# A change to a kernel

A Trainium2 kernel in raw Bass for eight cores. Each change is traced through the code before it is run; then its result is given, and at the end why.

## The inputs

From the reference program:

~~~python
kernel_name = 'mk_prb_d1_jaxref_1024_3e473a'
def setup_inputs(seed: int = 0):
    np.random.seed(seed)
    _w = jnp.asarray
    def _L0_attn_setup():
        import jax, jax.numpy as jnp
        import numpy as np
        B, N, D = (8, 2048, 1024)
        key = jax.random.key(seed)
        k1, k2, k3, k4 = jax.random.split(key, 4)
        data = jax.random.normal(k1, (B, N, D), dtype=jnp.float32)
        W1 = jax.random.normal(k2, (1, D), dtype=jnp.float32) * 0.02
        b1 = jnp.zeros((D,), dtype=jnp.float32)
        W2 = jax.random.normal(k3, (2 * D, D), dtype=jnp.float32) * 0.02
        return {'data': data, 'W1': W1, 'b1': b1, 'W2': W2}
    _L0_attn_in = _L0_attn_setup()
    def _L0_ffn_setup():
        import jax, jax.numpy as jnp
        import numpy as np
        D_MODEL, D_FF, RANK = (1024, 4096, 256)
        B, S = (4, 4096)
        key = jax.random.key(seed)
        ks = jax.random.split(key, 7)
        return {'x': jax.random.normal(ks[0], (B, S, D_MODEL), dtype=jnp.float32), 'U1': jax.random.normal(ks[1], (D_MODEL, RANK), dtype=jnp.float32) * 0.02, 'V1': jax.random.normal(ks[2], (RANK, D_FF), dtype=jnp.float32) * 0.02, 'b1': jnp.zeros((D_FF,), dtype=jnp.float32), 'U2': jax.random.normal(ks[3], (D_FF, RANK), dtype=jnp.float32) * 0.02, 'V2': jax.random.normal(ks[4], (RANK, D_MODEL), dtype=jnp.float32) * 0.02, 'b2': jnp.zeros((D_MODEL,), dtype=jnp.float32)}
    _L0_ffn_in = _L0_ffn_setup()
    _d = {
        "L0_attn_data": _L0_attn_in["data"],
        "L0_attn_W1": _L0_attn_in["W1"],
        "L0_attn_b1": _L0_attn_in["b1"],
        "L0_attn_W2": _L0_attn_in["W2"],
        "L0_ffn_U1": _L0_ffn_in["U1"],
        "L0_ffn_V1": _L0_ffn_in["V1"],
        "L0_ffn_b1": _L0_ffn_in["b1"],
        "L0_ffn_U2": _L0_ffn_in["U2"],
        "L0_ffn_V2": _L0_ffn_in["V2"],
        "L0_ffn_b2": _L0_ffn_in["b2"],
    }
    _x0 = _d["L0_attn_data"]
    _d["L0_attn_data"] = jax.random.normal(jax.random.fold_in(jax.random.key(seed), 1), (16, 2048, 1024), dtype=_x0.dtype)
    del _x0
    return _d
~~~

## The kernel

This version passes the check below.

~~~python
import numpy as np
import ml_dtypes
import concourse.bass as bass
import concourse.mybir as mybir
from contextlib import ExitStack
from concourse.bass_utils import run_bass_kernel_spmd
from concourse.alu_op_type import AluOpType
F32 = mybir.dt.float32
BF16 = mybir.dt.bfloat16
I32 = mybir.dt.int32
AFT = mybir.ActivationFunctionType
AX = mybir.AxisListType
MUL, ADD, SUB, MAX, MIN = (AluOpType.mult, AluOpType.add, AluOpType.subtract,
                           AluOpType.max, AluOpType.min)
NB = 2
SEQ = 2048
D = 1024
DC = 8
NT = 4
LAG = 3
ZCAP = 30.0
BATCHES = ((0, 2), (2, 4), (4, 8), (8, 12), (12, 16))
def ring_table():
    order = []
    for b in range(NB):
        order += [("sim", b, i, k) for i in range(16) for k in range(i // 4 + 1)]
        order += [("P", b, t, rc) for t in range(NT) for rc in range(2)]
        for t in range(NT):
            order += [("H", b, t, fc) for fc in range(32)]
            order += [("out", b, i, h) for i in range(4 * t, 4 * t + 4) for h in range(2)]
    at, freed, before = {}, [0] * 4, [None] * 4
    for n, key in enumerate(order):
        bank = n % 4
        at[key] = (bank, n // 4 + 1, before[bank])
        if key[0] == "out":
            _, b, i, h = key
            before[bank] = ("out", 2 * (16 * b + i) + h + 1)
        else:
            freed[bank] += 1
            before[bank] = ("s_free", freed[bank])
    return at
def chunk_numbers():
    at, n = {}, 0
    for b in range(NB):
        for i in range(16):
            for k in range(i // 4 + 1):
                at[b, i, k] = n
                n += 1
    return at
def build_program():
    nc = bass.Bass("TRN2", target_bir_lowering=False)
    es = ExitStack()
    x = nc.dram_tensor("x", [NB, SEQ, D], F32, kind="ExternalInput")
    W1 = nc.dram_tensor("W1", [128, 8], F32, kind="ExternalInput")
    b1 = nc.dram_tensor("b1", [128, 8], F32, kind="ExternalInput")
    W2 = nc.dram_tensor("W2", [2 * D, D], F32, kind="ExternalInput")
    U1 = nc.dram_tensor("U1", [D, 256], F32, kind="ExternalInput")
    V1 = nc.dram_tensor("V1", [256, 4096], F32, kind="ExternalInput")
    fb1 = nc.dram_tensor("fb1", [128, 32], F32, kind="ExternalInput")
    U2 = nc.dram_tensor("U2", [4096, 256], F32, kind="ExternalInput")
    V2 = nc.dram_tensor("V2", [256, D], F32, kind="ExternalInput")
    b2 = nc.dram_tensor("b2", [1, D], F32, kind="ExternalInput")
    idb = nc.dram_tensor("idb", [128, 128], BF16, kind="ExternalInput")
    out = nc.dram_tensor("out", [NB, SEQ, D], F32, kind="ExternalOutput")
    def sb(name, shape, dt=F32):
        return es.enter_context(nc.sbuf_tensor(name, shape, dt))
    def ps(name, shape, dt=F32):
        return es.enter_context(nc.psum_tensor(name, shape, dt))
    def sem(name):
        return es.enter_context(nc.semaphore("sem_" + name))
    w2sb = sb("w2sb", [128, 16 * 1024], BF16)
    u1sb = sb("u1sb", [128, 8 * 256], BF16)
    v1sb = sb("v1sb", [128, 2 * 4096], BF16)
    u2sb = sb("u2sb", [128, 32 * 256], BF16)
    v2sb = sb("v2sb", [128, 2 * 1024], BF16)
    xT = [sb(f"xT{i}", [128, 8 * 512], BF16) for i in range(5)]
    stage = sb("stage", [128, 12 * 1024])
    cf = [sb(f"cf{i}", [128, 8 * 512], BF16) for i in range(2)]
    xntok = [sb(f"xntok{i}", [128, 1024], BF16) for i in range(2)]
    hb = sb("hb", [128, 4 * 512], BF16)
    pT = [sb(f"pT{i}", [128, 2 * 512], BF16) for i in range(4)]
    b2b = sb("b2b", [128, 1024])
    bc = sb("bc", [128, 2048])
    identbf = sb("identbf", [128, 128], BF16)
    onesf = sb("onesf", [128, 128])
    w1c = sb("w1c", [128, 8])
    b1c = sb("b1c", [128, 8])
    fb1c = sb("fb1c", [128, 32])
    bnout = sb("bnout", [128, 4 * 12])
    mv = [sb(f"mv{i}", [128, 16 * 2]) for i in range(2)]
    a2 = sb("a2", [128, 32])
    i2 = sb("i2", [128, 32])
    y2 = sb("y2", [128, 32])
    t2 = sb("t2", [128, 32])
    nr = [sb(f"nr{i}", [128, 32]) for i in range(2)]
    biasn = [sb(f"biasn{i}", [128, 16]) for i in range(2)]
    rs3 = [sb(f"rs3{i}", [128, 16 * 3], BF16) for i in range(2)]
    cpart = sb("cpart", [128, 64])
    csum = sb("csum", [128, 16])
    cd = sb("cd", [128, 16])
    c3 = sb("c3", [128, 16 * 3], BF16)
    tiny = sb("tiny", [128, 2])
    hbf = [hb[:, i * 512:(i + 1) * 512] for i in range(4)]
    qT = hb[:, 0:1024]
    crows = hb[:, 1024:2048].bitcast(F32)
    slots = [stage[:, i * 1024:(i + 1) * 1024] for i in range(12)]
    z32 = [stage[:, (6 + 2 * h) * 1024:(8 + 2 * h) * 1024] for h in range(2)]
    zb = stage[:, 10 * 1024:12 * 1024].bitcast(BF16)
    sbank = [ps(f"s{i}", [128, 512]) for i in range(4)]
    qbank = [ps(f"q{i}", [128, 512]) for i in range(2)]
    tbank = [ps(f"tb{i}", [128, 512]) for i in range(2)]
    tbf = [t[:, :].bitcast(BF16) for t in tbank]
    const_in = sem("const_in")
    b2_in = sem("b2_in")
    x_full = [sem(f"x_full{i}") for i in range(12)]
    u1_in = sem("u1_in")
    v1_in = sem("v1_in")
    u2_in = sem("u2_in")
    w2_in = sem("w2_in")
    v2_in = sem("v2_in")
    set_done = sem("set_done")
    bn_done = [sem(f"bn_done{i}") for i in range(2)]
    v_col = sem("v_col")
    pre_sqrt = sem("pre_sqrt")
    sqrt_done = sem("sqrt_done")
    stat_done = [sem(f"stat_done{i}") for i in range(2)]
    r_split = [sem(f"r_split{i}") for i in range(2)]
    rb_full = sem("rb_full")
    rb_copied = sem("rb_copied")
    xn_full = [sem(f"xn_full{i}") for i in range(2)]
    tb_full = [sem(f"tb_full{i}") for i in range(2)]
    tb_free = [sem(f"tb_free{i}") for i in range(2)]
    s_full = [sem(f"s_full{i}") for i in range(4)]
    s_free = [sem(f"s_free{i}") for i in range(4)]
    c_split = sem("c_split")
    strips_full = sem("strips_full")
    strip0_copied = sem("strip0_copied")
    strips_copied = sem("strips_copied")
    cb_full = [sem(f"cb_full{i}") for i in range(2)]
    cb_copied = [sem(f"cb_copied{i}") for i in range(2)]
    z_ready = sem("z_ready")
    exp_done = sem("exp_done")
    ln_done = sem("ln_done")
    cf_done = sem("cf_done")
    q_full = [sem(f"q_full{i}") for i in range(2)]
    qc_done = [sem(f"qc_done{i}") for i in range(2)]
    res_ready = sem("res_ready")
    out_done = sem("out_done")
    st_done = [sem(f"st_done{i}") for i in range(4)]
    R = ring_table()
    CH = chunk_numbers()
    def slot_of(b, g):
        return xT[(4 * b + g) % 5]
    def tb_use(b, i):
        return 9 * b + i // 2 + 1
    def freed_before(e, key):
        _, _, prev = R[key]
        if prev is not None:
            what, value = prev
            e.wait_ge(out_done if what == "out" else s_free[R[key][0]], value)
    def bank_full(e, key):
        bank, n, _ = R[key]
        e.wait_ge(s_full[bank], n)
        return bank
    u1v = U1.rearrange("(c p) r -> p c r", p=128)
    v1v = V1.rearrange("(c p) f -> p c f", p=128)
    u2v = U2.rearrange("(c p) r -> p c r", p=128)
    v2v = V2.rearrange("(c p) d -> p c d", p=128)
    w2v = W2.rearrange("(c p) d -> p c d", p=128)
    b2bc, _ = bass.broadcast_tensor_aps(b2[0:1, :], b2b[:, :])
    def res_slot(n):
        return 2 + n % 4
    def sync_program(e):
        def tile_in(b, i, slot):
            e.dma_start(out=slots[slot], in_=x[b, i * 128:(i + 1) * 128, :]).then_inc(x_full[slot], 16)
        def residual(n):
            if n < 4:
                e.wait_ge(xn_full[0], 16)
            else:
                e.wait_ge(st_done[n % 4], 16 * (n // 4))
            tile_in(n // 16, n % 16, res_slot(n))
        for i in range(16):
            if i >= 12:
                e.wait_ge(xn_full[0], i - 12 + 1)
            tile_in(0, i, i % 12)
        for n in range(4):
            residual(n)
        for g in range(4):
            for j in range(4):
                if g == 0 and j < 2:
                    e.wait_ge(xn_full[0], 16)
                elif j < 2:
                    e.wait_ge(xn_full[1], 4 * g - 2 + j + 1)
                else:
                    e.wait_ge(bn_done[1], 4 * g + j - 2 + 1)
                tile_in(1, 4 * g + j, j % 2)
            for j in range(4):
                if j < 2:
                    e.wait_ge(bn_done[1], 4 * g + j + 2 + 1)
                else:
                    e.wait_ge(xn_full[1], 4 * g + j - 2 + 1)
                tile_in(1, 4 * g + j, j % 2)
            for n in range(4 * g + 4, 4 * g + 8):
                residual(n)
        for n in range(20, 32):
            residual(n)
    def tensor_program(e):
        def transposes(b, i):
            src, bank = xntok[i % 2], i % 2
            e.wait_ge(xn_full[b], i + 1)
            if tb_use(b, i) > 1:
                e.wait_ge(tb_free[bank], tb_use(b, i) - 1)
            for dc in range(DC):
                ins = e.transpose(tbf[bank][:, dc * 128:(dc + 1) * 128],
                                  src[:, dc * 128:(dc + 1) * 128], identbf[:, :])
            ins.then_inc(tb_full[bank], 1)
        def r_rows(b, n, j0, j1):
            e.wait_ge(r_split[b], n + 1)
            if 5 * b + n > 0:
                e.wait_ge(rb_copied, 5 * b + n)
            if b == 1:
                e.wait_ge(qc_done[1], n + 1)
            for j in range(j0, j1):
                for s in range(3):
                    ins = e.matmul(qbank[1][:, (j - j0) * 128:(j - j0 + 1) * 128],
                                   rs3[b][:, 3 * j + s:3 * j + s + 1].to_broadcast([128, 128]),
                                   identbf[:, :], start=(s == 0), stop=(s == 2))
            ins.then_inc(rb_full, 1)
        def column_sum(b, i, k, last):
            bank, _, _ = R["sim", b, i, k]
            e.wait_ge(s_free[bank], sims_freed[b, i, k])
            w = 512 if k < i // 4 else (i % 4) * 128
            e.matmul(qbank[0][32 * k:32 * k + 3, 0:w], rs3[b][:, 3 * i:3 * i + 3],
                     hbf[CH[b, i, k] % 4][:, 0:w], start=(i == 4 * k + 1), stop=last,
                     skip_group_check=True)
        def row_sums(b, g):
            e.wait_ge(c_split, 4 * b + g + 1)
            for jj in range(4):
                ins = e.matmul(qbank[0][32 * g:32 * g + 3, jj * 128:(jj + 1) * 128],
                               c3[:, 3 * (4 * g + jj):3 * (4 * g + jj) + 3], identbf[:, :],
                               start=False, stop=(g == 3 and jj == 3), skip_group_check=True)
            return ins
        def sims(b):
            pend = []
            for i in range(16):
                g = i // 4
                if b == 0:
                    if i == 0:
                        transposes(0, 0)
                        transposes(0, 1)
                        r_rows(0, 0, 0, 2)
                    if i == 2:
                        transposes(0, 2)
                        transposes(0, 3)
                        r_rows(0, 1, 2, 4)
                    if i == 4:
                        transposes(0, 4)
                        transposes(0, 5)
                        r_rows(0, 2, 4, 8)
                        transposes(0, 6)
                        transposes(0, 7)
                    if i == 7:
                        transposes(0, 8)
                        transposes(0, 9)
                    if i == 8:
                        r_rows(0, 3, 8, 12)
                        transposes(0, 10)
                        transposes(0, 11)
                    if i == 10:
                        transposes(0, 12)
                        transposes(0, 13)
                    if i == 11:
                        transposes(0, 14)
                        transposes(0, 15)
                    if i == 12:
                        r_rows(0, 4, 12, 16)
                e.wait_ge(tb_free[i % 2], tb_use(b, i))
                if i % 2 == 0 and i > 0:
                    e.wait_ge(tb_free[1], tb_use(b, i - 1))
                if b == 1 and i == 0:
                    e.wait_ge(qc_done[0], 4)
                own, s_ = slot_of(b, g), i % 4
                for k in range(g + 1):
                    key = ("sim", b, i, k)
                    bank = R[key][0]
                    freed_before(e, key)
                    w = 512 if k < g else (s_ + 1) * 128
                    other = slot_of(b, k)
                    for dc in range(DC):
                        ins = e.matmul(sbank[bank][:, 0:w],
                                       own[:, dc * 512 + s_ * 128:dc * 512 + (s_ + 1) * 128],
                                       other[:, dc * 512:dc * 512 + w],
                                       start=(dc == 0), stop=(dc == DC - 1))
                    ins.then_inc(s_full[bank], 1)
                    if len(pend) == 2:
                        column_sum(b, *pend.pop(0), False)
                    if k < g or s_ > 0:
                        pend.append((i, k))
                if s_ == 1 and g > 0:
                    row_sums(b, g - 1)
            return pend
        def project(b, t, rc):
            key = ("P", b, t, rc)
            bank = R[key][0]
            freed_before(e, key)
            src = slot_of(b, t)
            for dc in range(DC):
                ins = e.matmul(sbank[bank][:, :], u1sb[:, dc * 256 + rc * 128:dc * 256 + (rc + 1) * 128],
                               src[:, dc * 512:(dc + 1) * 512], start=(dc == 0), stop=(dc == DC - 1))
            ins.then_inc(s_full[bank], 1)
        def spread(b, g, ready, value, dst, done):
            e.wait_ge(ready, value)
            e.matmul(dst[:, :], onesf[32 * g:32 * g + 3, :], crows[32 * g:32 * g + 3, :],
                     start=True, stop=True).then_inc(done, 1)
        def hidden(b, t, fc):
            key = ("H", b, t, fc)
            bank = R[key][0]
            freed_before(e, key)
            for rc in range(2):
                ins = e.matmul(sbank[bank][:, :], v1sb[:, rc * 4096 + fc * 128:rc * 4096 + (fc + 1) * 128],
                               pT[t][:, rc * 512:(rc + 1) * 512], start=(rc == 0), stop=(rc == 1))
            ins.then_inc(s_full[bank], 1)
        def q_add(b, t, fc):
            bank = R["H", b, t, fc][0]
            e.wait_ge(s_free[bank], hidden_freed[b, t, fc])
            for rc in range(2):
                ins = e.matmul(qbank[rc][:, :], u2sb[:, fc * 256 + rc * 128:fc * 256 + (rc + 1) * 128],
                               hbf[fc % 4][:, :], start=(fc == 0), stop=(fc == 31))
                if fc == 31:
                    ins.then_inc(q_full[rc], 1)
        def ffn(b, t):
            for rc in range(2):
                bank = R["P", b, t, rc][0]
                e.wait_ge(s_free[bank], project_freed[b, t, rc])
            if b == 0 and t == 0:
                e.wait_ge(v1_in, 64)
            for fc in range(LAG):
                hidden(b, t, fc)
            for fc in range(32):
                if fc + LAG < 32:
                    hidden(b, t, fc + LAG)
                if fc == 0:
                    if t == 0:
                        e.wait_ge(strips_copied, 3 * (b + 1))
                        e.wait_ge(cb_copied[1], b + 1)
                        if b == 0:
                            e.wait_ge(u2_in, 64)
                    else:
                        e.wait_ge(qc_done[0], 4 * b + t)
                        e.wait_ge(qc_done[1], 4 * b + t)
                        if b == 0:
                            e.wait_ge(rb_copied, 5 + t)
                q_add(b, t, fc)
        def out_half(b, t, i, h):
            key = ("out", b, i, h)
            bank = R[key][0]
            freed_before(e, key)
            s_ = i % 4
            src, c = slot_of(b, t), cf[t % 2]
            for dc in range(DC):
                e.matmul(sbank[bank][:, :], src[:, dc * 512 + s_ * 128:dc * 512 + (s_ + 1) * 128],
                         w2sb[:, dc * 1024 + h * 512:dc * 1024 + h * 512 + 512],
                         start=(dc == 0), stop=False)
            e.wait_ge(cf_done, 2 * (4 * b + t) + 2)
            for dc in range(DC):
                e.matmul(sbank[bank][:, :], c[:, dc * 512 + s_ * 128:dc * 512 + (s_ + 1) * 128],
                         w2sb[:, (8 + dc) * 1024 + h * 512:(8 + dc) * 1024 + h * 512 + 512],
                         start=False, stop=False)
            e.wait_ge(qc_done[0], 4 * b + t + 1)
            e.wait_ge(qc_done[1], 4 * b + t + 1)
            for rc in range(2):
                ins = e.matmul(sbank[bank][:, :], qT[:, rc * 512 + s_ * 128:rc * 512 + (s_ + 1) * 128],
                               v2sb[:, rc * 1024 + h * 512:rc * 1024 + h * 512 + 512],
                               start=False, stop=(rc == 1))
            ins.then_inc(s_full[bank], 1)
        e.wait_ge(const_in, 64)
        e.wait_ge(set_done, 1)
        for b in range(NB):
            pend = sims(b)
            if b == 0:
                e.wait_ge(u1_in, 16)
            project(b, 0, 0)
            for i, k in pend:
                column_sum(b, i, k, True)
            project(b, 0, 1)
            row_sums(b, 3).then_inc(strips_full, 1)
            project(b, 1, 0)
            project(b, 1, 1)
            e.wait_ge(rb_copied, 5 if b == 0 else 9)
            spread(b, 0, strip0_copied, b + 1, qbank[1], cb_full[0])
            project(b, 2, 0)
            e.wait_ge(tb_free[0], tb_use(b, 14))
            spread(b, 1, strips_copied, 3 * b + 1, tbank[0], tb_full[0])
            project(b, 2, 1)
            e.wait_ge(tb_free[1], tb_use(b, 15))
            spread(b, 2, strips_copied, 3 * b + 2, tbank[1], tb_full[1])
            project(b, 3, 0)
            e.wait_ge(cb_copied[0], b + 1)
            spread(b, 3, strips_copied, 3 * b + 3, qbank[1], cb_full[1])
            project(b, 3, 1)
            for t in range(NT):
                ffn(b, t)
                if b == 0 and t == 0:
                    e.wait_ge(w2_in, 128)
                    e.wait_ge(v2_in, 16)
                for i in range(4 * t, 4 * t + 4):
                    out_half(b, t, i, 0)
                    if b == 0:
                        transposes(1, i)
                    out_half(b, t, i, 1)
                if b == 0:
                    r_rows(1, t, 4 * t, 4 * t + 4)
    sims_freed, project_freed, hidden_freed = {}, {}, {}
    count = [0] * 4
    for key in sorted((k for k in R if k[0] != "out"), key=lambda k: (R[k][1], R[k][0])):
        bank = R[key][0]
        count[bank] += 1
        {"sim": sims_freed, "P": project_freed, "H": hidden_freed}[key[0]][key[1:]] = count[bank]
    def vector_program(e):
        ncol = 0
        def after(ins):
            nonlocal ncol
            ncol += 1
            ins.then_inc(v_col, 1)
            return ncol
        def settle(ins):
            e.wait_ge(v_col, after(ins))
        def stats(b, i, slot, full):
            e.wait_ge(x_full[slot], full)
            o = bnout[:, 12 * (i % 4):12 * (i % 4) + 12]
            e.bn_stats(o[:, 0:6], slots[slot][:, 0:512])
            settle(e.bn_stats(o[:, 6:12], slots[slot][:, 512:1024]))
            e.bn_aggr(mv[b][:, 2 * i:2 * i + 2], o).then_inc(bn_done[b], 1)
        def column_math(b, n, j0, j1):
            m2 = mv[b][:, :].rearrange("p (i s) -> p i s", s=2)
            mean, var = m2[:, j0:j1, 0], m2[:, j0:j1, 1]
            u, sq = a2[:, j0:j1], a2[:, 16 + j0:16 + j1]
            ru, rs = i2[:, j0:j1], i2[:, 16 + j0:16 + j1]
            both = [v[:, :].rearrange("p (s i) -> p s i", s=2)[:, :, j0:j1] for v in (a2, i2, y2, t2, nr[b])]
            ab, ib, yb_, tb_, nb_ = both
            e.wait_ge(bn_done[b], j1)
            settle(e.tensor_scalar(out=u, in0=var, scalar1=1e-5, scalar2=None, op0=ADD))
            settle(e.reciprocal(ru, u))
            settle(e.tensor_tensor(out=t2[:, j0:j1], in0=var, in1=ru, op=MUL))
            settle(e.tensor_scalar(out=sq, in0=t2[:, j0:j1], scalar1=float(D), scalar2=1e-12, op0=MUL, op1=MAX))
            if b == 0:
                e.reciprocal(rs, sq).then_inc(pre_sqrt, 1)
                e.wait_ge(sqrt_done, n + 1)
                settle(e.tensor_tensor(out=tb_, in0=yb_, in1=yb_, op=MUL))
                settle(e.tensor_tensor(out=tb_, in0=tb_, in1=ab, op=MUL))
                settle(e.tensor_scalar(out=tb_, in0=tb_, scalar1=-0.5, scalar2=1.5, op0=MUL, op1=ADD))
                settle(e.tensor_tensor(out=nb_, in0=yb_, in1=tb_, op=MUL))
            else:
                a_int, y_int = ab.bitcast(I32), yb_.bitcast(I32)
                settle(e.tensor_scalar(out=y_int, in0=a_int, scalar1=1, scalar2=None,
                                       op0=AluOpType.arith_shift_right))
                settle(e.tensor_scalar(out=y_int, in0=y_int, scalar1=-1.0, scalar2=float(0x5f3759df),
                                       op0=MUL, op1=ADD))
                settle(e.tensor_scalar(out=ib, in0=ab, scalar1=-0.5, scalar2=None, op0=MUL))
                for it in range(3):
                    settle(e.tensor_tensor(out=tb_, in0=yb_, in1=yb_, op=MUL))
                    settle(e.tensor_tensor(out=tb_, in0=tb_, in1=ib, op=MUL))
                    settle(e.scalar_tensor_tensor(out=nb_ if it == 2 else yb_, in0=tb_, scalar=1.5, in1=yb_,
                                                  op0=ADD, op1=MUL))
            invs, r = nr[b][:, j0:j1], nr[b][:, 16 + j0:16 + j1]
            e.scalar_tensor_tensor(out=biasn[b][:, j0:j1], in0=mean, scalar=-1.0, in1=invs,
                                   op0=MUL, op1=MUL).then_inc(stat_done[b], 1)
            split3(r, t2[:, j0:j1], rs3[b], j0, j1).then_inc(r_split[b], 1)
        def split3(src, rest, dst, j0, j1):
            d = dst[:, :].rearrange("p (i s) -> p i s", s=3)
            settle(e.tensor_copy(d[:, j0:j1, 0], src))
            settle(e.tensor_tensor(out=rest, in0=src, in1=d[:, j0:j1, 0], op=SUB))
            settle(e.tensor_copy(d[:, j0:j1, 1], rest))
            return e.tensor_tensor(out=d[:, j0:j1, 2], in0=rest, in1=d[:, j0:j1, 1], op=SUB)
        def sim_row(b, i):
            g = i // 4
            for k in range(g + 1):
                bank = bank_full(e, ("sim", b, i, k))
                w = 512 if k < g else (i % 4 + 1) * 128
                if k == g:
                    e.wait_ge(rb_copied, copied_for(b, i))
                e.scalar_tensor_tensor(out=hbf[CH[b, i, k] % 4][:, 0:w], in0=sbank[bank][:, 0:w], scalar=0.0,
                                       in1=bc[:, k * 512:k * 512 + w], op0=MAX, op1=MUL,
                                       accum_out=cpart[:, 4 * i + k:4 * i + k + 1]).then_inc(s_free[bank], 1)
        def copied_for(b, i):
            if b == 1:
                return 9
            return next(n for n, (j0, j1) in enumerate(BATCHES) if i < j1) + 1
        def counter_part(b, g):
            cs = csum[:, 4 * g:4 * g + 4]
            bank = R["sim", b, 4 * g + 3, g][0]
            e.wait_ge(s_free[bank], sims_freed[b, 4 * g + 3, g])
            settle(e.tensor_reduce(out=cs, in_=cpart[:, 16 * g:16 * g + 16].rearrange("p (i k) -> p i k", k=4),
                                   op=ADD, axis=AX.X))
            settle(e.tensor_tensor(out=cs, in0=cs, in1=nr[b][:, 16 + 4 * g:16 + 4 * g + 4], op=MUL))
            split3(cs, cd[:, 4 * g:4 * g + 4], c3, 4 * g, 4 * g + 4).then_inc(c_split, 1)
        def soft_in(b, t, h):
            if t == 0:
                e.wait_ge(cb_copied[0], b + 1)
            elif t < 3:
                e.wait_ge(tb_free[t - 1], 9 * b + 9)
            else:
                e.wait_ge(cb_copied[1], b + 1)
            n = 2 * (4 * b + t) + h
            if n >= 2:
                e.wait_ge(ln_done, n - 1)
            for q in range(4):
                dc = 4 * h + q
                ins = e.tensor_scalar(out=z32[h][:, q * 512:(q + 1) * 512], in0=bc[:, t * 512:(t + 1) * 512],
                                      scalar1=w1c[:, dc:dc + 1], scalar2=b1c[:, dc:dc + 1], op0=MUL, op1=ADD)
            settle(ins)
            settle(e.tensor_copy(zb[:, h * 2048:(h + 1) * 2048], z32[h]))
            e.tensor_scalar(out=z32[h], in0=z32[h], scalar1=ZCAP, scalar2=None, op0=MIN).then_inc(z_ready, 1)
        def soft_out(b, t, h):
            n = 2 * (4 * b + t) + h
            e.wait_ge(ln_done, n + 1)
            c = cf[t % 2][:, h * 2048:(h + 1) * 2048]
            e.tensor_tensor(out=c, in0=c, in1=zb[:, h * 2048:(h + 1) * 2048], op=MAX).then_inc(cf_done, 1)
        def normalise(i):
            j = i % 4
            slot = j % 2
            e.wait_ge(x_full[slot], loads_before(i, True))
            e.wait_ge(stat_done[1], i // 4 + 1)
            e.wait_ge(tb_full[i % 2], tb_use(1, i - 2) if i >= 2 else tb_use(0, 14 + i))
            e.tensor_scalar(out=xntok[i % 2][:, :], in0=slots[slot], scalar1=nr[1][:, i:i + 1],
                            scalar2=biasn[1][:, i:i + 1], op0=MUL, op1=ADD).then_inc(xn_full[1], 1)
        def loads_before(i, again):
            g, j = i // 4, i % 4
            return 16 * (2 + 4 * g + (2 if again else 0) + j // 2 + 1)
        def out_tile(b, i):
            n = 16 * b + i
            e.wait_ge(res_ready, n + 1)
            for h in range(2):
                bank = bank_full(e, ("out", b, i, h))
                dst = slots[res_slot(n)][:, h * 512:(h + 1) * 512]
                e.tensor_tensor(out=dst, in0=sbank[bank][:, :], in1=dst, op=ADD).then_inc(out_done, 1)
        e.memset(onesf[:, :], 1.0)
        e.memset(cpart[:, :], 0.0).then_inc(set_done, 1)
        e.wait_ge(const_in, 64)
        e.wait_ge(set_done, 1)
        for b in range(NB):
            if b == 0:
                def st(i):
                    stats(0, i, i % 12, 16 * (i // 12 + 1))
                st(0)
                st(1)
                column_math(0, 0, 0, 2)
                st(2)
                st(3)
                column_math(0, 1, 2, 4)
                sim_row(0, 0)
                st(4)
                sim_row(0, 1)
                st(5)
                sim_row(0, 2)
                st(6)
                sim_row(0, 3)
                st(7)
                column_math(0, 2, 4, 8)
                st(8)
                st(9)
                sim_row(0, 4)
                counter_part(0, 0)
                st(10)
                sim_row(0, 5)
                st(11)
                column_math(0, 3, 8, 12)
                sim_row(0, 6)
                st(12)
                st(13)
                sim_row(0, 7)
                st(14)
                st(15)
                column_math(0, 4, 12, 16)
                sim_row(0, 8)
                counter_part(0, 1)
                for i in range(9, 13):
                    sim_row(0, i)
                counter_part(0, 2)
                for i in range(13, 16):
                    sim_row(0, i)
            else:
                for i in range(16):
                    sim_row(1, i)
                    if i in (4, 8, 12):
                        counter_part(1, i // 4 - 1)
            counter_part(b, 3)
            e.wait_ge(strips_full, b + 1)
            e.tensor_copy(crows[0:3, :], qbank[0][0:3, :]).then_inc(strip0_copied, 1)
            e.wait_ge(cb_full[0], b + 1)
            e.tensor_copy(bc[:, 0:512], qbank[1][:, :]).then_inc(cb_copied[0], 1)
            soft_in(b, 0, 0)
            soft_in(b, 0, 1)
            soft_out(b, 0, 0)
            soft_out(b, 0, 1)
            for t in range(NT):
                if t + 1 < NT:
                    soft_in(b, t + 1, 0)
                    soft_in(b, t + 1, 1)
                if b == 0:
                    for i in range(4 * t, 4 * t + 4):
                        stats(1, i, i % 2, loads_before(i, False))
                    column_math(1, t, 4 * t, 4 * t + 4)
                    normalise(4 * t)
                    normalise(4 * t + 1)
                e.wait_ge(q_full[0], 4 * b + t + 1)
                e.tensor_copy(qT[:, 0:512], qbank[0][:, :]).then_inc(qc_done[0], 1)
                out_tile(b, 4 * t)
                if b == 0:
                    normalise(4 * t + 2)
                out_tile(b, 4 * t + 1)
                if b == 0:
                    normalise(4 * t + 3)
                out_tile(b, 4 * t + 2)
                if t + 1 < NT:
                    soft_out(b, t + 1, 0)
                    soft_out(b, t + 1, 1)
                out_tile(b, 4 * t + 3)
    def scalar_program(e):
        def transposed(b, i):
            bank, s_ = i % 2, i % 4
            e.wait_ge(tb_full[bank], tb_use(b, i))
            dst = slot_of(b, i // 4)[:, :].rearrange("p (c f) -> p c f", c=8)
            e.copy(dst[:, :, s_ * 128:(s_ + 1) * 128],
                   tbf[bank].rearrange("p (c f) -> p c f", c=8)).then_inc(tb_free[bank], 1)
        def roots(n):
            j0, j1 = BATCHES[n]
            src, dst = [v[:, :].rearrange("p (s i) -> p s i", s=2)[:, :, j0:j1] for v in (i2, y2)]
            e.wait_ge(pre_sqrt, n + 1)
            e.activation(out=dst, in_=src, func=AFT.Sqrt).then_inc(sqrt_done, 1)
        def normalise(i):
            e.wait_ge(stat_done[0], next(n for n, (j0, j1) in enumerate(BATCHES) if i < j1) + 1)
            if i >= 2:
                e.wait_ge(tb_full[i % 2], tb_use(0, i - 2))
            e.activation(out=xntok[i % 2][:, :], in_=slots[i % 12], func=AFT.Identity,
                         scale=nr[0][:, i:i + 1], bias=biasn[0][:, i:i + 1]).then_inc(xn_full[0], 1)
        def r_copy(n, j0, j1):
            e.wait_ge(rb_full, n + 1)
            e.copy(bc[:, j0 * 128:j1 * 128], qbank[1][:, 0:(j1 - j0) * 128]).then_inc(rb_copied, 1)
        def projected(b, t):
            for rc in range(2):
                bank = bank_full(e, ("P", b, t, rc))
                e.copy(pT[t][:, rc * 512:(rc + 1) * 512], sbank[bank][:, :]).then_inc(s_free[bank], 1)
        def soft(b, t, h):
            n = 2 * (4 * b + t) + h
            e.wait_ge(z_ready, n + 1)
            e.activation(out=z32[h], in_=z32[h], func=AFT.Exp).then_inc(exp_done, 1)
            e.wait_ge(exp_done, n + 1)
            e.activation(out=cf[t % 2][:, h * 2048:(h + 1) * 2048], in_=z32[h], func=AFT.Ln,
                         bias=1.0).then_inc(ln_done, 1)
        def gelu_table():
            e.activation(out=tiny[:, 1:2], in_=tiny[:, 0:1], func=AFT.Gelu_apprx_tanh)
        for dst, src in ((identbf, idb), (w1c, W1), (b1c, b1), (fb1c, fb1)):
            e.dma_start(out=dst[:, :], in_=src[:, :]).then_inc(const_in, 16)
        e.dma_start(out=b2b[:, :], in_=b2bc).then_inc(b2_in, 16)
        e.wait_ge(set_done, 1)
        e.activation(out=tiny[:, 0:1], in_=onesf[:, 0:1], func=AFT.Copy)
        roots(0)
        normalise(0)
        normalise(1)
        transposed(0, 0)
        transposed(0, 1)
        r_copy(0, 0, 2)
        roots(1)
        normalise(2)
        normalise(3)
        transposed(0, 2)
        transposed(0, 3)
        r_copy(1, 2, 4)
        roots(2)
        normalise(4)
        normalise(5)
        transposed(0, 4)
        transposed(0, 5)
        r_copy(2, 4, 8)
        normalise(6)
        normalise(7)
        transposed(0, 6)
        transposed(0, 7)
        roots(3)
        normalise(8)
        normalise(9)
        transposed(0, 8)
        transposed(0, 9)
        normalise(10)
        r_copy(3, 8, 12)
        normalise(11)
        transposed(0, 10)
        transposed(0, 11)
        roots(4)
        normalise(12)
        normalise(13)
        transposed(0, 12)
        transposed(0, 13)
        normalise(14)
        normalise(15)
        transposed(0, 14)
        transposed(0, 15)
        r_copy(4, 12, 16)
        for b in range(NB):
            projected(b, 0)
            e.wait_ge(strips_full, b + 1)
            for g in range(1, 4):
                e.copy(crows[32 * g:32 * g + 3, :], qbank[0][32 * g:32 * g + 3, :]).then_inc(strips_copied, 1)
            projected(b, 1)
            for g in (1, 2):
                if g == 2:
                    bank = bank_full(e, ("P", b, 2, 0))
                    e.copy(pT[2][:, 0:512], sbank[bank][:, :]).then_inc(s_free[bank], 1)
                e.wait_ge(tb_full[g - 1], 9 * b + 9)
                e.copy(bc[:, g * 512:(g + 1) * 512], tbank[g - 1][:, :]).then_inc(tb_free[g - 1], 1)
            bank = bank_full(e, ("P", b, 2, 1))
            e.copy(pT[2][:, 512:1024], sbank[bank][:, :]).then_inc(s_free[bank], 1)
            soft(b, 0, 0)
            e.wait_ge(cb_full[1], b + 1)
            e.copy(bc[:, 1536:2048], qbank[1][:, :]).then_inc(cb_copied[1], 1)
            projected(b, 3)
            soft(b, 0, 1)
            for t in range(NT):
                gelu_table()
                for fc in range(32):
                    bank = bank_full(e, ("H", b, t, fc))
                    e.activation(out=hbf[fc % 4][:, :], in_=sbank[bank][:, :], func=AFT.Gelu_apprx_tanh,
                                 bias=fb1c[:, fc:fc + 1]).then_inc(s_free[bank], 1)
                e.wait_ge(q_full[1], 4 * b + t + 1)
                e.copy(qT[:, 512:1024], qbank[1][:, :]).then_inc(qc_done[1], 1)
                if t + 1 < NT:
                    soft(b, t + 1, 0)
                    soft(b, t + 1, 1)
                if b == 0:
                    for i in range(4 * t, 4 * t + 4):
                        transposed(1, i)
                    r_copy(5 + t, 4 * t, 4 * t + 4)
    def gpsimd_program(e):
        e.wait_ge(x_full[8], 16)
        e.dma_start(out=u1sb[:, :].rearrange("p (c r) -> p c r", c=8), in_=u1v).then_inc(u1_in, 16)
        for j in range(4):
            c, hh = j // 2, j % 2
            e.dma_start(out=v1sb[:, c * 4096 + hh * 2048:c * 4096 + (hh + 1) * 2048],
                        in_=v1v[:, c, hh * 2048:(hh + 1) * 2048]).then_inc(v1_in, 16)
        for j in range(4):
            e.dma_start(out=u2sb[:, j * 2048:(j + 1) * 2048].rearrange("p (c r) -> p c r", c=8),
                        in_=u2v[:, 8 * j:8 * (j + 1), :]).then_inc(u2_in, 16)
        for j in range(8):
            e.dma_start(out=w2sb[:, j * 2048:(j + 1) * 2048].rearrange("p (c r) -> p c r", c=2),
                        in_=w2v[:, 2 * j:2 * (j + 1), :]).then_inc(w2_in, 16)
        e.dma_start(out=v2sb[:, :].rearrange("p (c r) -> p c r", c=2), in_=v2v).then_inc(v2_in, 16)
        e.wait_ge(b2_in, 16)
        def add_b2(n):
            slot = res_slot(n)
            e.wait_ge(x_full[slot], 16 * ((2 if slot < 4 else 1) + n // 4 + 1))
            e.tensor_tensor(out=slots[slot], in0=slots[slot], in1=b2b[:, :], op=ADD).then_inc(res_ready, 1)
        add_b2(0)
        add_b2(1)
        for n in range(32):
            if n + 2 < 32:
                add_b2(n + 2)
            e.wait_ge(out_done, 2 * (n + 1))
            e.dma_start(out=out[n // 16, (n % 16) * 128:(n % 16 + 1) * 128, :],
                        in_=slots[res_slot(n)]).then_inc(st_done[n % 4], 16)
        for k in range(4):
            e.wait_ge(st_done[k], 16 * 8)
    with nc.Block() as block:
        @block.tensor
        def _(e):
            tensor_program(e)
        @block.vector
        def _(e):
            vector_program(e)
        @block.scalar
        def _(e):
            scalar_program(e)
        @block.gpsimd
        def _(e):
            gpsimd_program(e)
        @block.sync
        def _(e):
            sync_program(e)
    es.close()
    return nc
def kernel(L0_attn_data, L0_attn_W1, L0_attn_b1, L0_attn_W2,
           L0_ffn_U1, L0_ffn_V1, L0_ffn_b1, L0_ffn_U2, L0_ffn_V2, L0_ffn_b2):
    n = 8
    def h(a):
        a = np.asarray(a)
        assert a.dtype == np.float32, a.dtype
        return a
    xfull = np.ascontiguousarray(h(L0_attn_data))
    com = {
        "W1": np.ascontiguousarray(h(L0_attn_W1).reshape(8, 128).T),
        "b1": np.ascontiguousarray(h(L0_attn_b1).reshape(8, 128).T),
        "W2": np.ascontiguousarray(h(L0_attn_W2)),
        "U1": np.ascontiguousarray(h(L0_ffn_U1)),
        "V1": np.ascontiguousarray(h(L0_ffn_V1)),
        "fb1": np.ascontiguousarray(h(L0_ffn_b1).reshape(32, 128).T),
        "U2": np.ascontiguousarray(h(L0_ffn_U2)),
        "V2": np.ascontiguousarray(h(L0_ffn_V2)),
        "b2": np.ascontiguousarray(h(L0_ffn_b2).reshape(1, 1024)),
        "idb": np.eye(128, dtype=np.float32).astype(ml_dtypes.bfloat16),
    }
    nc = build_program()
    in_maps = [dict(com, x=np.ascontiguousarray(xfull[2 * c:2 * c + 2])) for c in range(n)]
    res = run_bass_kernel_spmd(nc, in_maps, core_ids=list(range(n)))
    return np.concatenate([res.results[c]["out"] for c in range(n)], axis=0)
~~~

## The check

Each version is built for the chip and then run in the instruction-level simulator with its race detector on. The run must end, and the outputs must be finite and agree with the reference within bounds. A version can fail by a data race, a semaphore race, a deadlock, NaN or inf, wrong values, a read of memory that it has not written, or a refusal by the build. The simulator fills memory that was never written with NaN and refuses most reads of bytes that still belong to an earlier tile. The race detector takes semaphore waits and drains, with what follows from them, as order. Queue order serves between TensorE's matmuls and transposes, except in the row-tile case below; on another engine it does not order a compute instruction's write after an earlier compute instruction's read, whatever the distance. It also counts as data races, when nothing orders them, two engines on one PSUM bank and 32-partition quadrant, reads included; two matmuls from different row tiles of one tiling mode into one bank and quadrant; and two Pool instructions in which different Q7 cores both read or both write the same 16 partitions, the cores being counted from each operand's start partition. A wait on an engine's compute instruction covers its earlier compute instructions. Most reads of SBUF or PSUM bytes last written under another tensor's name are refused, padding included.

## Change 1, to the kernel above

~~~diff
--- before.py
+++ after.py
@@ -130,6 +130,7 @@
     xn_full = [sem(f"xn_full{i}") for i in range(2)]
     tb_full = [sem(f"tb_full{i}") for i in range(2)]
     tb_free = [sem(f"tb_free{i}") for i in range(2)]
+    turned = sem("turned")
     s_full = [sem(f"s_full{i}") for i in range(4)]
     s_free = [sem(f"s_free{i}") for i in range(4)]
     c_split = sem("c_split")
@@ -152,7 +153,10 @@
     def slot_of(b, g):
         return xT[(4 * b + g) % 5]
     def tb_use(b, i):
-        return 9 * b + i // 2 + 1
+        assert b == 0
+        return i // 2 + 1
+    def tb_spread(b):
+        return 9 + b
     def freed_before(e, key):
         _, _, prev = R[key]
         if prev is not None:
@@ -173,6 +177,14 @@
     def sync_program(e):
         def tile_in(b, i, slot):
             e.dma_start(out=slots[slot], in_=x[b, i * 128:(i + 1) * 128, :]).then_inc(x_full[slot], 16)
+        def turn(i):
+            e.wait_ge(xn_full[1], i + 1)
+            if i == 4 * (i // 4) and i > 0:
+                e.wait_ge(out_done, 2 * i)
+            s_ = i % 4
+            dst = slot_of(1, i // 4)[:, :].rearrange("p (c f) -> p c f", c=8)
+            e.dma_start_transpose(out=dst[:, :, s_ * 128:(s_ + 1) * 128],
+                                  in_=xntok[i % 2][:, :]).then_inc(turned, 16)
         def residual(n):
             if n < 4:
                 e.wait_ge(xn_full[0], 16)
@@ -195,12 +207,15 @@
                     e.wait_ge(bn_done[1], 4 * g + j - 2 + 1)
                 tile_in(1, 4 * g + j, j % 2)
             for j in range(4):
+                if j == 2:
+                    turn(4 * g)
+                    turn(4 * g + 1)
                 if j < 2:
                     e.wait_ge(bn_done[1], 4 * g + j + 2 + 1)
-                else:
-                    e.wait_ge(xn_full[1], 4 * g + j - 2 + 1)
                 tile_in(1, 4 * g + j, j % 2)
             for n in range(4 * g + 4, 4 * g + 8):
+                if n < 4 * g + 6:
+                    turn(n - 2)
                 residual(n)
         for n in range(20, 32):
             residual(n)
@@ -274,9 +289,12 @@
                         transposes(0, 15)
                     if i == 12:
                         r_rows(0, 4, 12, 16)
-                e.wait_ge(tb_free[i % 2], tb_use(b, i))
-                if i % 2 == 0 and i > 0:
-                    e.wait_ge(tb_free[1], tb_use(b, i - 1))
+                if b == 0:
+                    e.wait_ge(tb_free[i % 2], tb_use(b, i))
+                    if i % 2 == 0 and i > 0:
+                        e.wait_ge(tb_free[1], tb_use(b, i - 1))
+                else:
+                    e.wait_ge(turned, 16 * (i + 1))
                 if b == 1 and i == 0:
                     e.wait_ge(qc_done[0], 4)
                 own, s_ = slot_of(b, g), i % 4
@@ -389,10 +407,10 @@
             e.wait_ge(rb_copied, 5 if b == 0 else 9)
             spread(b, 0, strip0_copied, b + 1, qbank[1], cb_full[0])
             project(b, 2, 0)
-            e.wait_ge(tb_free[0], tb_use(b, 14))
+            e.wait_ge(tb_free[0], tb_spread(b) - 1)
             spread(b, 1, strips_copied, 3 * b + 1, tbank[0], tb_full[0])
             project(b, 2, 1)
-            e.wait_ge(tb_free[1], tb_use(b, 15))
+            e.wait_ge(tb_free[1], tb_spread(b) - 1)
             spread(b, 2, strips_copied, 3 * b + 2, tbank[1], tb_full[1])
             project(b, 3, 0)
             e.wait_ge(cb_copied[0], b + 1)
@@ -405,8 +423,6 @@
                     e.wait_ge(v2_in, 16)
                 for i in range(4 * t, 4 * t + 4):
                     out_half(b, t, i, 0)
-                    if b == 0:
-                        transposes(1, i)
                     out_half(b, t, i, 1)
                 if b == 0:
                     r_rows(1, t, 4 * t, 4 * t + 4)
@@ -498,7 +514,7 @@
             if t == 0:
                 e.wait_ge(cb_copied[0], b + 1)
             elif t < 3:
-                e.wait_ge(tb_free[t - 1], 9 * b + 9)
+                e.wait_ge(tb_free[t - 1], tb_spread(b))
             else:
                 e.wait_ge(cb_copied[1], b + 1)
             n = 2 * (4 * b + t) + h
@@ -521,7 +537,10 @@
             slot = j % 2
             e.wait_ge(x_full[slot], loads_before(i, True))
             e.wait_ge(stat_done[1], i // 4 + 1)
-            e.wait_ge(tb_full[i % 2], tb_use(1, i - 2) if i >= 2 else tb_use(0, 14 + i))
+            if i >= 2:
+                e.wait_ge(turned, 16 * (i - 1))
+            else:
+                e.wait_ge(tb_full[i], tb_use(0, 14 + i))
             e.tensor_scalar(out=xntok[i % 2][:, :], in0=slots[slot], scalar1=nr[1][:, i:i + 1],
                             scalar2=biasn[1][:, i:i + 1], op0=MUL, op1=ADD).then_inc(xn_full[1], 1)
         def loads_before(i, again):
@@ -707,7 +726,7 @@
                 if g == 2:
                     bank = bank_full(e, ("P", b, 2, 0))
                     e.copy(pT[2][:, 0:512], sbank[bank][:, :]).then_inc(s_free[bank], 1)
-                e.wait_ge(tb_full[g - 1], 9 * b + 9)
+                e.wait_ge(tb_full[g - 1], tb_spread(b))
                 e.copy(bc[:, g * 512:(g + 1) * 512], tbank[g - 1][:, :]).then_inc(tb_free[g - 1], 1)
             bank = bank_full(e, ("P", b, 2, 1))
             e.copy(pT[2][:, 512:1024], sbank[bank][:, :]).then_inc(s_free[bank], 1)
@@ -728,8 +747,6 @@
                     soft(b, t + 1, 0)
                     soft(b, t + 1, 1)
                 if b == 0:
-                    for i in range(4 * t, 4 * t + 4):
-                        transposed(1, i)
                     r_copy(5 + t, 4 * t, 4 * t + 4)
     def gpsimd_program(e):
         e.wait_ge(x_full[8], 16)
~~~

### Trace

1. The diff, hunk by hunk.
- A semaphore `turned` is added.
- `tb_use` becomes `i // 2 + 1` with `assert b == 0`. `tb_spread(b)` is 9 + b.
- `turn(i)` on the sync queue transposes `xntok[i % 2]` by DMA into `slot_of(1, i // 4)` and adds 16 to `turned`.
- The sync loop places `turn(4g)` and `turn(4g+1)` before the j = 2 reload, and `turn(4g+2)` and `turn(4g+3)` before the first two residual loads.
- `sims(1)` waits on `turned` instead of `tb_free`.
- The spreads, `soft_in` and the scalar copies use `tb_spread`.
- `transposes(1, i)` and `transposed(1, i)` go, with their waits on `xn_full[1]`, `tb_free` and `tb_full`.
- Vector `normalise(i)` waits for `turned` at 16·(i−1) when i ≥ 2.

2. Do the `tb` counts agree? Batch 0 makes eight uses of each bank, and `tb_use(0, 14) = 8`. The spread for b = 0 waits `tb_free` at 9−1 = 8 and raises `tb_full` to 9. The scalar copy waits 9 and frees to 9. For b = 1 the spread waits 9, raises to 10, and the copy waits 10. `soft_in` at t = 1, 2 waits 9 or 10. Every remaining `tb_use` call has b = 0: those in `sims` are under `if b == 0`, vector uses `tb_use(0, 14 + i)` = 8, and scalar calls it only for batch 0. The assert is never hit.

3. Is the transpose legal? The input is bf16 [128, 1024] in SBUF and the output is an SBUF view [128, 8, 128], with 128-element runs at offsets that are multiples of 256 bytes. The queue is SP. The Trainium skill's DMA page asks for HWDGE, an SBUF destination, two-byte data, a partition count that is a multiple of 16 and 32-byte alignment. All of these hold. Element (f, c·128+p) goes to (p, c, f), which is the layout the PE path made, if the call spreads its 1024 output rows over p and c; the printed lines do not show the builder's shape rule. All transposes come from one stream, so the corruption between two streams does not arise.

4. Are the destinations free? `slot_of(1, 0)` is `xT[4]`, unused by batch 0, which uses `xT[0..3]`. Groups 1, 2 and 3 land in `xT[0]`, `xT[1]` and `xT[2]`. `turn(4)` waits `out_done` at 8, so both halves of output tiles 0 to 3 have been added, after the matmuls that read `xT[0]`. `turn(8)` waits 16 and `turn(12)` waits 24. `turn(5)` to `turn(7)` follow `turn(4)`'s wait on the same issuing sequencer. This closes.

5. Can the sync queue deadlock? For g = 0 the second loads of tiles 0 and 1 wait `bn_done[1]` 3 and 4. Then `turn(0)` and `turn(1)` wait `xn_full[1]` 1 and 2, which need only those loads and `stat_done[1]`. Tiles 2 and 3 are reloaded next. `turn(2)` waits `xn_full[1]` 3, raised after `out_tile(0, 0)`, whose residual is already loaded. `residual(4)` then waits for store 0. Pool reaches store 0 after `add_b2(2)`, which needs only `residual(2)`. `turn(3)` follows `out_tile(0, 1)`. `add_b2(4)` comes at n = 2, and `residual(4)` needs nothing later than store 0. In the last trip, `turn(12)` needs `out_done` 24, reached at the end of t = 2, and the residuals before it suffice. No cycle appears.

6. Are the stage slots still protected? The j = 2 reload of slot 0 lost its explicit wait on `xn_full[1]` at 4g+1, but `turn(4g)` has just made that wait. The j = 3 reload of slot 1 follows `turn(4g+1)`'s wait at 4g+2. Both overwrites are ordered after the normalise that reads the slot.

7. Does a wait on `turned` name one transfer? The sync lines are:
`e.wait_ge(xn_full[1], i + 1)` then `e.dma_start_transpose(...).then_inc(turned, 16)`.
The vector program runs `normalise(0)` and `normalise(1)` back to back. Neither waits on `turned`, because i < 2 takes the `tb_full[i]` branch. Thus `xn_full[1]` can reach 2 before `turn(0)` has finished, and sync has no wait on `turned` at all between `turn(0)` and `turn(1)`. Both transposes can be in flight on one semaphore.

8. Who waits inside that window? `normalise(2)` executes `e.wait_ge(turned, 16 * (i - 1))`, that is 16. It means `turn(0)` alone, since it then overwrites `xntok[0]`. With two transfers open, a count of 16 can be made of some increments from `turn(0)` and some from `turn(1)`. The skill's DMA page says exactly this of two DMAs in flight sharing one semaphore: a wait for 16·(k+1) can pass before DMA k has fully landed, because completion is not FIFO per issuing engine and each engine's part counts separately.

9. Could another wait order `turn(1)`'s issue after `turn(0)`'s completion? `turn(1)` needs only `xn_full[1]` at 2. `normalise(1)` needs `x_full[1]`, `stat_done[1]` and `tb_full[1]` at 8, all independent of `turned`. `out_done` is tested only at i = 4, 8, 12. Nothing orders them, so both can be open at once.

10. Does it recur? `normalise(3)` waits 32, and `turn(2)` cannot be issued before `normalise(2)`, so that wait covers `turn(0)` and `turn(1)`, but only if `normalise(2)` was released properly. `normalise(4)` waits 48 for `turn(2)`, but it too first waits `x_full[0]`, at 144, for a reload queued behind `turn(3)`. So does every `normalise(i)` with i ≥ 2: the second load of its tile is queued behind `turn(i - 2)`. In `sims(1)` PE waits `turned` at 16·(i + 1), and at i = 14 the value 240 can be met with part of `turn(15)` while `turn(14)` is unfinished.

11. Do the other passing semaphores share this form? `x_full` is one per slot, with each reload gated by a consumer. `st_done` is one per residual slot. `const_in`, `v1_in`, `u2_in` and `w2_in` are waited only at their full sum. `turned` is the only DMA semaphore waited at partial sums with more than one transfer open.

12. Did the removed transposes carry other orders? `r_rows(1, t)` still waits `r_split`, `rb_copied` and `qc_done[1]`. `r_copy(5+t)` writes `bc` block t only after `r_split[1]`, which vector raises after `soft_in(t)` read it. Vector `sim_row(1, i)` still waits `rb_copied` 9. These close.

13. Weighing. Counts, slots, destinations and progress hold. The fault is the shared `turned`: the wait at 240 in `sims(1)` can be met by either of two unordered transposes. It is a structural semaphore race. The remaining uncertainty is the builder's shape rule for the transpose and whether the detector treats a queue's completions as unordered, as the skill does. The forecast is a semaphore race.

Verdict before the run: it fails with a semaphore race (chance of passing: 14 in 100).

### Result

The version failed with a semaphore race.

~~~text
SemaphoreRace: PE (I-2744) waits for semaphore $137 sem_turned >= 240, which can be met by SP (I-6669) (incremented it to 240) and also by SP (I-6673) (incremented it to 256): on hardware the wait may pass after either.
~~~

## Trying a fix

Step 10 found this: PE's `turned` wait at 240 is its i = 14 wait, the increment to 240 likely `turn(14)`, that to 256 likely `turn(15)`. A repair must count the open transfers apart; parity follows `xntok[i % 2]`.

~~~diff
--- before.py
+++ after.py
@@ -131,5 +131,5 @@
     tb_full = [sem(f"tb_full{i}") for i in range(2)]
     tb_free = [sem(f"tb_free{i}") for i in range(2)]
-    turned = sem("turned")
+    turned = [sem(f"turned{i}") for i in range(2)]
     s_full = [sem(f"s_full{i}") for i in range(4)]
     s_free = [sem(f"s_free{i}") for i in range(4)]
@@ -185,5 +185,5 @@
             dst = slot_of(1, i // 4)[:, :].rearrange("p (c f) -> p c f", c=8)
             e.dma_start_transpose(out=dst[:, :, s_ * 128:(s_ + 1) * 128],
-                                  in_=xntok[i % 2][:, :]).then_inc(turned, 16)
+                                  in_=xntok[i % 2][:, :]).then_inc(turned[i % 2], 16)
         def residual(n):
             if n < 4:
@@ -295,5 +295,5 @@
                         e.wait_ge(tb_free[1], tb_use(b, i - 1))
                 else:
-                    e.wait_ge(turned, 16 * (i + 1))
+                    e.wait_ge(turned[i % 2], 16 * (i // 2 + 1))
                 if b == 1 and i == 0:
                     e.wait_ge(qc_done[0], 4)
@@ -539,5 +539,5 @@
             e.wait_ge(stat_done[1], i // 4 + 1)
             if i >= 2:
-                e.wait_ge(turned, 16 * (i - 1))
+                e.wait_ge(turned[i % 2], 16 * (i // 2))
             else:
                 e.wait_ge(tb_full[i], tb_use(0, 14 + i))
~~~

`turn(i)` follows `normalise(i)`, which now waits for `turn(i - 2)` on the same semaphore, so each holds one open transfer. Vector waits 16·(i // 2) and PE 16·(i // 2 + 1), ending at 128. PE reaches every i in order, so both parities are covered. One more semaphore is used. The remaining risk is a fault hidden by the first, chiefly the element order that the transpose writes into the three-dimensional view. Chance of passing: 82 in 100.

The patched version passed the check.

The pass confirms that one semaphore per parity ends the race with counts that progress; the patched version was not run on a chip. It cures the fault: for i ≥ 2, `turn(i)` follows `normalise(i)`'s wait for `turn(i - 2)`. The two transposes may still overlap, and only one more semaphore is spent. "A repair must count the open transfers apart" is too strong: ordering each `turn` after the previous one's completion would also serve.

## Why change 1 failed

The Trainium skill's DMA page gives the rule: two DMAs in flight on one semaphore can meet the earlier one's count before its data has landed, and one issuing engine gives no completion order. Before the change, PE and scalar instructions raised `tb_full` and `tb_free` by 1 per bank, so each count named one finished use. The DMA page supports harm on a chip; that was not run.

The trace in hindsight. The forecast was right. Step 7 decided it, and step 10 named the very wait in the message. One claim of step 10 is false: the wait at 32 in `normalise(3)` does not by itself cover `turn(1)`, even if `normalise(2)` was released properly. `normalise(2)` has run by then, so `turn(2)` may be open, but `normalise(3)` first waits `x_full[1]` for a reload queued behind `turn(1)`, so `turn(1)` owes nothing there. The message shows only the PE wait; step 8's wait at 16 in `normalise(2)` comes after its `x_full[0]` wait at 96, so both transposes have landed by then and it is not ambiguous. Step 3 rested on the builder's shape rule for the transpose, which is not printed; the pass settles that it builds and gives the right layout in the simulator. The pass also bears out steps 2, 4, 5, 6 and 12 there, except for one phrase: step 5 says that `xn_full[1]` at 1 and 2 needs only the loads and `stat_done[1]`, but `normalise(0)` and `normalise(1)` also wait for `tb_full` at 8, as step 9 says of the second. Batch 0's transposes raise that count before the point is reached, so no deadlock follows.

To carry over. For every partial count waited on a DMA semaphore that the waiting engine's earlier waits do not already show to be met, check whether a transfer that the count leaves out can be issued before the wait has passed and before the counted transfers have finished. If it can, one cure is to give each transfer in flight its own semaphore; others are to issue the later transfer only after a wait for the earlier one's full count, or to wait only at the full sum of the open transfers, as for `const_in`.
